# A change to a kernel

A Trainium2 kernel in Tile for eight cores. Each change is traced through the code before it is run; then its result is given, and at the end why.

## The inputs

From the reference program:

~~~python
kernel_name = 'mk_macaron_d1_jaxref_r4_9c28f5'
~~~

The reference program's inputs, by name, type and shape, before any split over the cores:

~~~text
L0_attn_x: bfloat16 [2, 2048, 256]
L0_attn_Wq: bfloat16 [256, 256]
L0_attn_Wk: bfloat16 [256, 256]
L0_attn_Wv: bfloat16 [256, 256]
L0_attn_bv: bfloat16 [256]
L0_attn_Wo: bfloat16 [256, 256]
L0_attn_bo: bfloat16 [256]
L0_ffn_W_fc: bfloat16 [1024, 256]
L0_ffn_W_proj: bfloat16 [256, 1024]
~~~

## The kernel

This version passes the check below.

~~~python
import ml_dtypes
import numpy as np
import concourse.bass as bass
from concourse import mybir
BF = mybir.dt.bfloat16
F32 = mybir.dt.float32
OP = mybir.AluOpType
ACT = mybir.ActivationFunctionType
AX = mybir.AxisListType
GB = 3
E = 256
NF = 1024
EPS = 1e-5
EXP_SCALE = 0.25
def input_shard_spec():
    return {}
def _spike_thresholds():
    beta, thr, steps = 0.9, 1.0, 5
    def count(y):
        m, n = 0.0, 0
        for _ in range(steps):
            reset = 1.0 if m > thr else 0.0
            m = beta * m + y - reset * thr
            n += 1 if m > thr else 0
        return n
    out = []
    for k in range(steps):
        lo, hi = 0.0, 4.0
        for _ in range(200):
            mid = 0.5 * (lo + hi)
            if count(mid) > k:
                hi = mid
            else:
                lo = mid
        out.append(float(lo))
    return out
def _rope_tables():
    h = np.arange(128) % 8
    inv = 1.0 / 10000.0 ** ((2 * h).astype(np.float64) / 16.0)
    tab = np.zeros((8, 128, 2, 2, 128), np.float32)
    for r in range(8):
        for hf in range(2):
            pos = 1024 * hf + 128 * r + np.arange(128)
            ang = (pos[None, :].astype(np.float32) * inv[:, None].astype(np.float32)).astype(np.float64)
            tab[r, :, hf, 0, :] = np.cos(ang)
            tab[r, :, hf, 1, :] = np.sin(ang)
    return tab.reshape(8 * 128, 512)
def kernel(tc, ins, outs):
    nc = tc.nc
    THR = _spike_thresholds()
    x_d, wq_d, wk_d, wv_d = ins["L0_attn_x"], ins["L0_attn_Wq"], ins["L0_attn_Wk"], ins["L0_attn_Wv"]
    bv_d, wo_d, bo_d = ins["L0_attn_bv"], ins["L0_attn_Wo"], ins["L0_attn_bo"]
    wfc_d, wpj_d = ins["L0_ffn_W_fc"], ins["L0_ffn_W_proj"]
    out_d = outs[0]
    rope_d = nc.inline_tensor(_rope_tables(), name="rope_tab")
    ident_d = nc.inline_tensor(np.eye(128).astype(ml_dtypes.bfloat16), name="ident_tab")
    pid = nc.sync.partition_id()
    import contextlib
    es = contextlib.ExitStack()
    with es:
        cst = es.enter_context(tc.tile_pool(name="cst", bufs=1))
        wk = es.enter_context(tc.tile_pool(name="wk", bufs=3))
        pp = es.enter_context(tc.tile_pool(name="pp", bufs=6))
        ps_s = es.enter_context(tc.tile_pool(name="ps_s", bufs=2, space=bass.MemoryType.PSUM))
        ps_a = es.enter_context(tc.tile_pool(name="ps_a", bufs=1, space=bass.MemoryType.PSUM))
        ps_m = es.enter_context(tc.tile_pool(name="ps_m", bufs=7 - 2 * GB, space=bass.MemoryType.PSUM))
        xs = {}
        for b in range(2):
            for hf in range(2):
                xs[b, hf] = cst.tile([128, E], BF, name=f"x_{b}_{hf}")
        def load_x(b, hf):
            nc.sync.dma_start(out=xs[b, hf][:], in_=x_d[b, bass.ds(pid * 128 + 1024 * hf, 128), :])
        ident = cst.tile([128, 128], BF, name="ident")
        wfc = cst.tile([128, 8, E], BF, name="wfc")
        wpj = cst.tile([128, 2, NF], BF, name="wpj")
        wqkv = cst.tile([128, 3, 2, E], BF, name="wqkv")
        rope = cst.tile([128, 2, 2, 128], F32, name="rope")
        wo = cst.tile([128, 2, E], BF, name="wo")
        bvr = cst.tile([1, E], BF, name="bvr")
        bo_t = cst.tile([128, E], BF, name="bo_t")
        bo10 = cst.tile([128, E], F32, name="bo10")
        x10 = {k: cst.tile([128, E], F32, name=f"x10_{k[0]}_{k[1]}") for k in xs}
        nc.scalar.dma_start(out=ident[:], in_=ident_d[:, :])
        nc.scalar.dma_start(out=wfc[:, 0:4, :], in_=wfc_d[0:512, :].rearrange("(t p) e -> p t e", p=128))
        nc.scalar.dma_start(out=wfc[:, 4:8, :], in_=wfc_d[512:1024, :].rearrange("(t p) e -> p t e", p=128))
        nc.scalar.dma_start(out=wpj[:], in_=wpj_d[:, :].rearrange("(t p) e -> p t e", p=128))
        load_x(0, 0)
        load_x(0, 1)
        for i, w in enumerate((wq_d, wk_d, wv_d)):
            nc.sync.dma_start(out=wqkv[:, i, :, :], in_=w[:, :].rearrange("(t p) e -> p t e", p=128))
        nc.sync.dma_start(
            out=rope[:].rearrange("p a b c -> p (a b c)"), in_=rope_d[bass.ds(pid * 128, 128), :]
        )
        nc.sync.dma_start(out=bvr[:], in_=bv_d[:].rearrange("(o e) -> o e", o=1))
        nc.sync.dma_start(out=wo[:], in_=wo_d[:, :].rearrange("(t p) e -> p t e", p=128))
        nc.sync.dma_start(out=bo_t[:], in_=bo_d[:].rearrange("(o e) -> o e", o=1).to_broadcast([128, E]))
        load_x(1, 0)
        load_x(1, 1)
        mhalf = cst.tile([128, 1], F32, name="mhalf")
        nc.gpsimd.memset(mhalf[:], -0.5)
        es.enter_context(tc.manual_schedule())
        full_cols = [0]
        tail = [False]
        LAST = (1, 1)
        qkr, vr, orv, gat = {}, {}, {}, {}
        for b in range(2):
            for hf in range(2):
                qkr[b, hf] = cst.tile([128, 8, 256], BF, name=f"qkr_{b}_{hf}")
                vr[b, hf] = cst.tile([16, 8, 2, 128], BF, name=f"vr_{b}_{hf}")
                if (b, hf) == LAST:
                    for n in range(2):
                        gat[b, hf, n] = cst.tile([64, 8, E], BF, name=f"gat_{b}_{hf}_{n}")
                else:
                    gat[b, hf, 0] = cst.tile([128, 8, E], BF, name=f"gat_{b}_{hf}")
                for c in range(2):
                    orv[b, hf, c] = cst.tile([128, 8, 32], F32, name=f"orv_{b}_{hf}_{c}")
        vaug = {}
        for b in range(2):
            for hf in range(2):
                vaug[b, hf] = cst.tile([128, 8, 2, 32], BF, name=f"vaug_{b}_{hf}")
                nc.gpsimd.memset(vaug[b, hf][:], 1.0)
        for k in qkr:
            nc.vector.memset(qkr[k][:], 0.0)
        shared = [t[:] for g in (qkr, vr, orv, gat) for t in g.values()]
        cc = es.enter_context(
            tc.collective(replica_groups=[list(range(8))], shared_outs=shared, sems=20)
        )
        sem_i = [0]
        def next_sem():
            s = cc.sems[sem_i[0]]
            sem_i[0] += 1
            return s
        front_mode = [0]
        def scratch(dt, cols):
            n = 2048 // (4 if dt == F32 else 2)
            if front_mode[0] is not None:
                front_mode[0] += 1
                if front_mode[0] % 3:
                    return ps_s.tile([128, GB * n], dt, tag="s", name="psb")
            return ps_m.tile([128, n], dt, tag="m", name="pm")
        accs = ps_a.tile([128, 2, 256], F32, tag="acc", name="accs")
        wfcT = cst.tile([128, 2, NF], BF, name="wfcT")
        wpjT = cst.tile([128, 8, E], BF, name="wpjT")
        wqk = cst.tile([128, 2, 2, 2, 128], BF, name="wqk")
        wv = cst.tile([128, 2, 2, 128], BF, name="wv")
        woT = cst.tile([128, 2, E], BF, name="woT")
        woc = cst.tile([128, 2, 2, 128], BF, name="woc")
        bv_t = cst.tile([128, 2], F32, name="bv_t")
        bvp = cst.tile([1, 2, 128], BF, name="bvp")
        one = cst.tile([1, 1], BF, name="one")
        def w_fc(hh):
            ps = scratch(BF, 1024)
            for eh in range(2):
                for f in range(4):
                    o = (eh * 4 + f) * 128
                    nc.tensor.transpose(ps[:, o : o + 128], wfc[:, 4 * hh + f, 128 * eh : 128 * eh + 128], ident[:])
            nc.scalar.copy(wfcT[:, 0, 512 * hh : 512 * hh + 512], ps[:, 0:512])
            nc.vector.tensor_copy(wfcT[:, 1, 512 * hh : 512 * hh + 512], ps[:, 512:1024])
        def w_pj(hh):
            ps = scratch(BF, 1024)
            for f in range(4):
                for dh in range(2):
                    o = (f * 2 + dh) * 128
                    ft = 4 * hh + f
                    nc.tensor.transpose(ps[:, o : o + 128], wpj[:, dh, 128 * ft : 128 * ft + 128], ident[:])
            src = ps[:, 0:1024].rearrange("p (t e) -> p t e", t=4)
            (nc.vector.tensor_copy if hh else nc.scalar.copy)(wpjT[:, 4 * hh : 4 * hh + 4, :], src)
        def w_qkv(i):
            ps = scratch(BF, 512)
            for eh in range(2):
                for hh in range(2):
                    o = (eh * 2 + hh) * 128
                    nc.tensor.transpose(ps[:, o : o + 128], wqkv[:, i, hh, 128 * eh : 128 * eh + 128], ident[:])
            for eh in range(2):
                src = ps[:, eh * 256 : eh * 256 + 256]
                if i < 2:
                    src = src.rearrange("p (S u h two) -> p two u S h", S=8, u=2, two=2)
                    for par in range(2):
                        nc.scalar.copy(wqk[:, i, eh, par, :].rearrange("p (u S h) -> p u S h", u=2, S=8), src[:, par])
                else:
                    nc.scalar.copy(
                        wv[:, eh, :, :].rearrange("p u (S d) -> p u S d", S=8),
                        src.rearrange("p (S u d) -> p u S d", S=8, u=2),
                    )
        def w_bv():
            nc.vector.memset(one[:], 1.0)
            nc.vector.tensor_copy(
                bvp[:].rearrange("p u (S d) -> p u S d", S=8), bvr[:].rearrange("p (S u d) -> p u S d", S=8, u=2)
            )
            ps = scratch(F32, 2)
            for u in range(2):
                nc.tensor.matmul(ps[:, u : u + 1], bvp[:, u, :], one[:], start=True, stop=True)
            nc.vector.tensor_copy(bv_t[:], ps[:, 0:2])
        def w_o():
            wov = wo[:].rearrange("p t (S u d) -> p t u S d", S=8, u=2)
            for t in range(2):
                nc.gpsimd.tensor_copy(woc[:, t, :, :].rearrange("p u (S d) -> p u S d", S=8), wov[:, t])
            yield 1
            ps = scratch(BF, 512)
            for u in range(2):
                for t in range(2):
                    o = (u * 2 + t) * 128
                    nc.tensor.transpose(ps[:, o : o + 128], woc[:, t, u, :], ident[:])
            nc.vector.tensor_copy(woT[:].rearrange("p u e -> p (u e)"), ps[:, 0:512])
        def layer_norm(src, p0, n, out, eps, slack):
            rows = slice(p0, p0 + n)
            st = wk.tile([128, 6], F32, tag="st", name="st")
            mv = wk.tile([128, 2], F32, tag="mv", name="mv")
            rs = wk.tile([128, 2], F32, tag="rs", name="rs")
            xn = wk.tile([128, E], BF, tag="xn", name="xn")
            xnT = wk.tile([128, 2, 128], BF, tag="xnT", name="xnT")
            nc.vector.bn_stats(st[rows], src[rows])
            nc.vector.bn_aggr(mv[rows], st[rows])
            nc.vector.tensor_scalar_add(rs[rows, 0:1], mv[rows, 1:2], eps)
            nc.gpsimd.tensor_tensor(rs[rows, 1:2], rs[rows, 0:1], mhalf[rows], op=OP.pow)
            yield 1.5 if slack else 1
            nc.vector.tensor_scalar(
                xn[rows], src[rows], scalar1=mv[rows, 0:1], scalar2=rs[rows, 1:2], op0=OP.subtract, op1=OP.mult
            )
            if slack and not tail[0]:
                yield 1
            pt = scratch(BF, 256)
            for eh in range(2):
                nc.tensor.transpose(
                    pt[:, 128 * eh : 128 * eh + n], xn[rows, 128 * eh : 128 * eh + 128], ident[rows, rows]
                )
            nc.vector.tensor_copy(
                xnT[:, :, 0:n], pt[:, 0:256].rearrange("p (a b) -> p a b", a=2)[:, :, 0:n]
            )
            out.append(xnT)
            yield 1
        def ffn(xnT, p0, n, resid, dst, idle):
            rows = slice(p0, p0 + n)
            h = wk.tile([128, 8, 128], BF, tag="h", name="h")
            r = wk.tile([128, 8, 128], BF, tag="r", name="r")
            for half in range(2):
                pf = scratch(F32, 512)
                for f4 in range(4):
                    ft = half * 4 + f4
                    for eh in range(2):
                        nc.tensor.matmul(
                            pf[:, f4 * n : f4 * n + n],
                            wfcT[:, eh, 128 * ft : 128 * ft + 128],
                            xnT[:, eh, 0:n],
                            start=eh == 0,
                            stop=eh == 1,
                        )
                full_cols[0] += 8 * n
                rr = r[:, half * 4 : half * 4 + 4, 0:n]
                hh = h[:, half * 4 : half * 4 + 4, 0:n]
                pv = pf[:, 0 : 4 * n].rearrange("p (a b) -> p a b", a=4)
                if idle or tail[0]:
                    nc.scalar.activation(rr, pv, ACT.Relu)
                    nc.vector.tensor_mul(hh, rr, rr)
                else:
                    nc.vector.tensor_scalar_max(rr, pv, 0.0)
                    nc.vector.tensor_mul(hh, rr, rr)
                yield 1
            if not (idle or tail[0]):
                yield 1
            py = scratch(F32, 512)
            for ft in range(8):
                nc.tensor.matmul(
                    py[rows, 0:E], h[:, ft, 0:n], wpjT[:, ft, :], start=ft == 0, stop=ft == 7
                )
                full_cols[0] += E
                if ft == 3 and not (idle or tail[0]):
                    yield -1
            cur = resid
            for t in THR:
                nc.vector.scalar_tensor_tensor(
                    dst[rows], py[rows, 0:E], t, cur[rows], op0=OP.is_gt, op1=OP.add
                )
                cur = dst
            yield 2.5
        x1s = {}
        def stage1(b, hf, front, vfront=False):
            x = xs[b, hf]
            x1 = cst.tile([128, E], F32, name=f"x1_{b}_{hf}")
            o = []
            yield from layer_norm(x, 0, 128, o, EPS, not front)
            yield from ffn(o[0], 0, 128, x10[b, hf], x1, front)
            yield from layer_norm(x1, 0, 128, o, 100.0 * EPS, not front)
            xnT = o[1]
            t1 = wk.tile([128, 2, 2, 128], BF, tag="t1", name="t1")
            t2 = wk.tile([128, 2, 2, 128], BF, tag="t2", name="t2")
            qks = wk.tile([128, 2, 2, 128], BF, tag="qks", name="qks")
            pt = scratch(F32, 512)
            full_cols[0] += 1024
            for par in range(2):
                for i in range(2):
                    c = (par * 2 + i) * 128
                    for eh in range(2):
                        nc.tensor.matmul(
                            pt[:, c : c + 128], wqk[:, i, eh, par, :], xnT[:, eh, :], start=eh == 0, stop=eh == 1
                        )
            for k, tt in enumerate((t1, t2)):
                tab = rope[:, hf, k, :].unsqueeze(1).to_broadcast([128, 4, 128])
                nc.vector.tensor_mul(
                    tt[:].rearrange("p a i t -> p (a i) t"), pt[:, 0:512].rearrange("p (a t) -> p a t", a=4), tab
                )
            nc.vector.tensor_sub(qks[:, 0], t1[:, 0], t2[:, 1])
            nc.vector.tensor_add(qks[:, 1], t1[:, 1], t2[:, 0])
            sem = next_sem()
            inc = 0
            for rep in range(2):
                for u in range(2):
                    g = 32 * (2 * rep + u)
                    inc += cc.remote_dma_broadcast_einops(
                        qkr[b, hf][g : g + 16, :, :],
                        qks[64 * u : 64 * u + 64, :, :, :].rearrange("p a i t -> p a (i t)"),
                        remote_sem=sem,
                        rearrange="R (S h) a f -> S (a h) R f",
                        sizes={"h": 8, "a": 2},
                    )
            yield 1
            pv = scratch(F32, 256)
            vs = wk.tile([128, 2, 128], BF, tag="vs", name="vs")
            for u in range(2):
                for eh in range(2):
                    nc.tensor.matmul(
                        pv[:, u * 128 : u * 128 + 128], wv[:, eh, u, :], xnT[:, eh, :], start=eh == 0, stop=eh == 1
                    )
            for u in range(2):
                if vfront:
                    nc.scalar.activation(
                        vs[:, u, :], pv[:, u * 128 : u * 128 + 128], ACT.Identity, bias=bv_t[:, u : u + 1]
                    )
                else:
                    nc.vector.tensor_scalar_add(vs[:, u, :], pv[:, u * 128 : u * 128 + 128], bv_t[:, u : u + 1])
            inc += cc.remote_dma_broadcast_einops(
                vr[b, hf][:], vs[:], remote_sem=sem, rearrange="R (S d) u f -> S d R u f"
            )
            cc.wait_inc(sem, inc, acquire=[qkr[b, hf][:], vr[b, hf][:]])
            nc.gpsimd.tensor_tensor(x1[:], x1[:], bo10[:], op=OP.add)
            x1s[b, hf] = x1
            yield 3
            pvt = scratch(BF, 256)
            for j in range(8):
                for u in range(2):
                    c = (j * 2 + u) * 16
                    nc.tensor.transpose(pvt[:, c : c + 16], vr[b, hf][0:16, j, u, :], ident[0:16, 0:16])
            nc.vector.tensor_copy(
                vaug[b, hf][:, :, :, 0:16], pvt[:, 0:256].rearrange("p (j u d) -> p j u d", j=8, u=2)
            )
        def stage2(b, hf, ns, idle):
            p0, m = 64 * ns[0], 64 * len(ns)
            onT = wk.tile([128, 2, 128], BF, tag="onT", name="onT")
            for k, n in enumerate(ns):
                ov = orv[b, hf, n][:].rearrange("p (a x) i -> p a x i", x=2)
                rd = wk.tile([128, 4, 32], F32, tag="rd", name="rd")
                nc.vector.reciprocal(rd[:], ov[:, :, 1, :])
                nc.vector.tensor_mul(
                    onT[:, :, 64 * k : 64 * k + 64].rearrange("p u (n i) -> p u n i", n=2),
                    ov[:, :, 0, :].rearrange("p (u n) i -> p u n i", u=2),
                    rd[:].rearrange("p (u n) i -> p u n i", u=2),
                )
                yield 1.5 if k + 1 < len(ns) else (1 if tail[0] else 2)
            rows = slice(p0, p0 + m)
            po = scratch(F32, 256)
            for u in range(2):
                nc.tensor.matmul(po[rows, 0:E], onT[:, u, 0:m], woT[:, u, :], start=u == 0, stop=u == 1)
            x2 = wk.tile([128, E], F32, tag="x2", name="x2")
            nc.vector.scalar_tensor_tensor(
                x2[rows], po[rows, 0:E], 10.0, x1s[b, hf][rows], op0=OP.mult, op1=OP.add
            )
            o = []
            yield from layer_norm(x2, p0, m, o, 100.0 * EPS, not idle)
            ot = wk.tile([128, E], BF, tag="ot", name="ot")
            yield from ffn(o[0], p0, m, x2, x2, idle)
            if idle or tail[0]:
                nc.scalar.mul(ot[rows], x2[rows], 0.1)
            else:
                nc.vector.tensor_scalar_mul(ot[rows], x2[rows], 0.1)
            sem = next_sem()
            key = (b, hf, ns[0])
            inc = cc.remote_dma_broadcast_einops(gat[key][:], ot[rows], remote_sem=sem, repeat="R p f -> S p R f")
            cc.wait_inc(sem, inc, acquire=[gat[key][:]])
            nc.sync.dma_start(
                out=out_d[b, 1024 * hf : 1024 * hf + 1024, :].rearrange("(R p) e -> p R e", p=128)[rows],
                in_=gat[key][:],
            )
        def unit_groups(hf):
            k0 = 8 * hf
            bank = {}
            for u in range(2):
                bank["A", u] = [(k0, u, 0, 0)]
                bank["B", u] = [(k0 + 1, u, 1, 0), (k0 + 7, u, 7, 448)]
                bank["C", u] = [(k0 + 2, u, 2, 0), (k0 + 6, u, 6, 384)]
                bank["D", u] = [(k0 + 3, u, 3, 0), (k0 + 5, u, 5, 320)]
                bank["E", u] = [(k0 + 4, u, 4, 0)]
            dg = [[("A", 0), ("A", 1), ("B", 0)], [("B", 1), ("C", 0), ("C", 1)], [("D", 0), ("D", 1)], [("E", 0), ("E", 1)]]
            groups = [([bank[k] for k in g], True) for g in dg]
            full = [[(kb, u, 0, 0)] for kb in range(8 * hf) for u in range(2)]
            groups += [(full[i : i + GB], False) for i in range(0, len(full), GB)]
            return groups
        KR = 32
        class Unit:
            def __init__(self, k, b, hf, n):
                self.b, self.hf, self.n = b, hf, n
                self.acc = accs[:, k % 2, :]
                self.groups = unit_groups(hf)
                self.first = {0: True, 1: True}
                self.left = [sum(it[1] == u for g, _ in self.groups for bk in g for it in bk) for u in range(2)]
        def scores(un, g, fill):
            sc = ps_s.tile([128, GB * 512], F32, tag="s", name="sc")
            for _ in range(fill):
                nc.tensor.matmul(sc[:, 0:512], ident[:], wfcT[:, 0, 0:512], start=True, stop=True)
            qt = qkr[un.b, un.hf]
            used = set()
            for bi, bank in enumerate(g):
                u = bank[0][1]
                rt = u if u not in used else u + 2
                used.add(rt)
                for kb, _, S0, off in bank:
                    o = bi * 512 + off
                    nc.tensor.matmul(
                        sc[:, o : o + 64 * (8 - S0)],
                        qkr[un.b, kb // 8][32 * rt : 32 * rt + KR, kb % 8, 128:256],
                        qt[32 * rt : 32 * rt + KR, S0:8, 64 * un.n : 64 * un.n + 64],
                        start=True,
                        stop=True,
                    )
            return sc
        def expo(un, g, diag, sc):
            P = pp.tile([128, GB, 512], BF, tag="P", name="P")
            nb = len(g)
            w = 256 if g[0][0][2] == 4 else 512
            nc.scalar.activation(
                P[:, 0:nb, 0:w],
                sc[:].rearrange("p (a c) -> p a c", a=GB)[:, 0:nb, 0:w],
                ACT.Exp,
                scale=EXP_SCALE,
            )
            if diag:
                def mask(v, c):
                    nc.gpsimd.affine_select(
                        out=v, in_=v, pattern=[[0, c], [1, 64]], compare_op=OP.is_ge,
                        fill=0.0, base=64 * un.n, channel_multiplier=-1,
                    )
                mask(P[:, 0:nb, 0:64], nb)
                offs = [(bi, bk[1][3]) for bi, bk in enumerate(g) if len(bk) > 1]
                while offs:
                    bi, o = offs.pop(0)
                    c = 1
                    while offs and offs[0] == (bi + c, o):
                        offs.pop(0)
                        c += 1
                    mask(P[:, bi : bi + c, o : o + 64], c)
            return P
        def pv(un, g, P):
            for bi, bank in enumerate(g):
                for kb, u, S0, off in bank:
                    nS = 8 - S0
                    Pv = P[:, bi, off : off + 64 * nS].rearrange("p (S nh i) -> p nh S i", nh=2, i=32)
                    un.left[u] -= 1
                    for nh in range(2):
                        q = (u * 2 + nh) * 32
                        nc.tensor.matmul(
                            un.acc[q : q + 32, 32 * S0 : 256],
                            vaug[un.b, kb // 8][:, kb % 8, u, :],
                            Pv[:, nh],
                            start=un.first[u],
                            stop=un.left[u] == 0,
                            tile_position=(0, q),
                        )
                    un.first[u] = False
        def send_acc(un):
            os_ = wk.tile([128, 256], F32, tag="os", name="os")
            nc.vector.tensor_copy(os_[:], un.acc)
            sem = next_sem()
            key = (un.b, un.hf, un.n)
            inc = cc.remote_dma_broadcast_einops(
                orv[key][:],
                os_[:].rearrange("p (S i) -> p S i", S=8),
                remote_sem=sem,
                rearrange="R (a d) S i -> S (R d) a i",
                sizes={"a": 8, "d": 16},
            )
            cc.wait_inc(sem, inc, acquire=[orv[key][:]])
        def w_o_job():
            yield from w_o()
        def warm(n):
            for _ in range(n):
                nc.tensor.matmul(
                    accs[:].rearrange("p a b -> p (a b)"), ident[:], wfcT[:, 0, 0:512], start=True, stop=True
                )
        ja = stage1(0, 0, True, True)
        jb = stage1(0, 1, True)
        next(ja)
        w_fc(0)
        w_fc(1)
        next(ja)
        nc.scalar.mul(x10[0, 0][:], xs[0, 0][:], 10.0)
        next(jb)
        next(ja)
        next(jb)
        next(ja)
        w_pj(0)
        w_pj(1)
        next(jb)
        next(ja)
        next(ja)
        w_qkv(0)
        w_qkv(1)
        nc.scalar.mul(x10[0, 1][:], xs[0, 1][:], 10.0)
        next(jb)
        w_qkv(2)
        warm(3)
        next(ja)
        w_bv()
        next(ja)
        nc.scalar.mul(bo10[:], bo_t[:], 10.0)
        nc.scalar.mul(x10[1, 0][:], xs[1, 0][:], 10.0)
        nc.scalar.mul(x10[1, 1][:], xs[1, 1][:], 10.0)
        next(ja)
        warm(4)
        for _ in ja:
            pass
        front_mode[0] = None
        order = [(0, 0, 0), (0, 0, 1), (0, 1, 0), (0, 1, 1), (1, 0, 0), (1, 0, 1), (1, 1, 0), (1, 1, 1)]
        units = [Unit(k, *o) for k, o in enumerate(order)]
        steps = [(un, gi) for un in units for gi in range(len(un.groups))]
        LAG = 3
        FILL = 700
        N = len(steps)
        starts = [
            (0, True, jb),
            (5, False, w_o_job()),
            (6, False, stage1(1, 0, False)),
            (14, False, stage1(1, 1, False)),
            (18, False, stage2(0, 0, [0, 1], False)),
            (31, False, stage2(0, 1, [0, 1], False)),
            (41, False, stage2(1, 0, [0, 1], False)),
            (51, False, stage2(1, 1, [0], False)),
        ]
        jobs = []
        scs, Ps = {}, {}
        def do_scores(i, fill=0):
            un, gi = steps[i]
            scs[i] = scores(un, un.groups[gi][0], fill)
        def do_pv(i):
            un, gi = steps[i]
            pv(un, un.groups[gi][0], Ps.pop(i))
            if gi == len(un.groups) - 1:
                send_acc(un)
        hold = [None]
        def run_jobs(i):
            used = False
            for job in list(jobs):
                ready, pe, gen = job
                if ready > i or (pe and (used or hold[0] not in (None, gen)) and not tail[0]):
                    continue
                used = used or pe
                try:
                    d = next(gen)
                    if pe:
                        hold[0] = gen if d < 0 else None
                    job[0] = i + int(abs(d))
                    job[1] = d == int(d)
                except StopIteration:
                    jobs.remove(job)
                    if pe:
                        hold[0] = None
        do_scores(0)
        for i in range(N):
            un, gi = steps[i]
            g, diag = un.groups[gi]
            if i + 1 < N:
                fill = 0
                if i >= 2:
                    fill = max(0, -(-(FILL - full_cols[0]) // 512))
                full_cols[0] = max(0, full_cols[0] + 512 * fill - FILL)
                do_scores(i + 1, fill)
            Ps[i] = expo(un, g, diag, scs.pop(i))
            if i >= LAG and i % 2:
                do_pv(i - LAG)
                do_pv(i - LAG + 1)
            while starts and starts[0][0] <= i:
                jobs.append([i, starts[0][1], starts.pop(0)[2]])
            run_jobs(i)
        for i in sorted(Ps):
            do_pv(i)
        front_mode[0] = 0
        tail[0] = True
        k = N
        last = [N + 3, False, stage2(1, 1, [1], True)]
        jobs.append(last)
        while jobs:
            run_jobs(k)
            k += 1
~~~

## The check

Each version is built for the chip and then run in the instruction-level simulator with its race detector on. The run must end, and the outputs must be finite and agree with the reference within bounds. A version can fail by a data race, a semaphore race, a deadlock, NaN or inf, wrong values, a read of memory that it has not written, or a refusal by the build. The simulator fills memory that was never written with NaN and refuses most reads of bytes that still belong to an earlier tile. Tile gives a tile its slot at its first write; tiles of one tag take their slots in the order in which the code first writes them, while other ready work may be reordered; a deadlock over slots is found when the kernel is built.

## Change 1, to the kernel above

~~~diff
--- before.py
+++ after.py
@@ -107,10 +107,7 @@
             for hf in range(2):
                 qkr[b, hf] = cst.tile([128, 8, 256], BF, name=f"qkr_{b}_{hf}")
                 vr[b, hf] = cst.tile([16, 8, 2, 128], BF, name=f"vr_{b}_{hf}")
-                if (b, hf) == LAST:
-                    for n in range(2):
-                        gat[b, hf, n] = cst.tile([64, 8, E], BF, name=f"gat_{b}_{hf}_{n}")
-                else:
+                if True:
                     gat[b, hf, 0] = cst.tile([128, 8, E], BF, name=f"gat_{b}_{hf}")
                 for c in range(2):
                     orv[b, hf, c] = cst.tile([128, 8, 32], F32, name=f"orv_{b}_{hf}_{c}")
@@ -490,14 +487,14 @@
         next(ja)
         w_fc(0)
         w_fc(1)
+        w_pj(0)
         next(ja)
         nc.scalar.mul(x10[0, 0][:], xs[0, 0][:], 10.0)
         next(jb)
         next(ja)
+        next(ja)
+        w_pj(1)
         next(jb)
-        next(ja)
-        w_pj(0)
-        w_pj(1)
         next(jb)
         next(ja)
         next(ja)
@@ -514,7 +511,7 @@
         nc.scalar.mul(x10[1, 0][:], xs[1, 0][:], 10.0)
         nc.scalar.mul(x10[1, 1][:], xs[1, 1][:], 10.0)
         next(ja)
-        warm(4)
+        warm(12)
         for _ in ja:
             pass
         front_mode[0] = None
@@ -522,7 +519,7 @@
         units = [Unit(k, *o) for k, o in enumerate(order)]
         steps = [(un, gi) for un in units for gi in range(len(un.groups))]
         LAG = 3
-        FILL = 700
+        FILL = 1000
         N = len(steps)
         starts = [
             (0, True, jb),
@@ -532,7 +529,7 @@
             (18, False, stage2(0, 0, [0, 1], False)),
             (31, False, stage2(0, 1, [0, 1], False)),
             (41, False, stage2(1, 0, [0, 1], False)),
-            (51, False, stage2(1, 1, [0], False)),
+            (52, False, stage2(1, 1, [0, 1], False)),
         ]
         jobs = []
         scs, Ps = {}, {}
@@ -568,7 +565,7 @@
             g, diag = un.groups[gi]
             if i + 1 < N:
                 fill = 0
-                if i >= 2:
+                if True:
                     fill = max(0, -(-(FILL - full_cols[0]) // 512))
                 full_cols[0] = max(0, full_cols[0] + 512 * fill - FILL)
                 do_scores(i + 1, fill)
@@ -584,8 +581,6 @@
         front_mode[0] = 0
         tail[0] = True
         k = N
-        last = [N + 3, False, stage2(1, 1, [1], True)]
-        jobs.append(last)
         while jobs:
             run_jobs(k)
             k += 1
~~~

### Trace

1. The diff, in order.
- Hunk 1: `if True:` gives (1,1) one `gat[1,1,0]` of [128, 8, E] in place of two [64, 8, E] tiles. It touches pool `cst` and the `shared` list.
- Hunk 2: `w_pj(0)` moves up behind `w_fc(1)`, `w_pj(1)` goes behind the fourth `next(ja)`, and one `next(jb)` moves behind it. It touches `wpjT` and scratch tags "s" and "m".
- Hunk 3: `warm(4)` becomes `warm(12)`, on the `accs` bank.
- Hunk 4: `FILL` goes from 700 to 1000.
- Hunk 5: the last start becomes `(52, False, stage2(1, 1, [0, 1], False))`. It touches `orv[1,1,0]`, `orv[1,1,1]` and `gat[1,1,0]`.
- Hunk 6: `if i >= 2` becomes `if True`, so fills may also run at i = 0 and 1.
- Hunk 7: the `last` job for n = 1 after the loop is removed.

2. Hunk 1, names and shapes. Are all keys of `gat` still present? The only stage2 for (1,1) now has `ns = [0, 1]`, so `key = (1, 1, 0)`, which exists. Then p0 = 0, m = 128, `ot[rows]` has 128 rows, and the destination [128, 8, E] matches `repeat="R p f -> S p R f"` as for the other three units. Bytes per partition drop from 2 × 4096 to 4096, so space shrinks.

3. Semaphores. `sems=20` were asked for. The calls to `next_sem` are 4 (stage1), 8 (send_acc) and now 4 (stage2), 16 in all against 17 before. Each message still has its own semaphore.

4. Hunk 2: is `wpjT` complete before its first reader? The yields of `ja` with slack False and idle True are: 1 after pow, 2 after xnT, 3 and 4 after the two fc halves, 5 after py. The new order is ja1, w_fc(0), w_fc(1), w_pj(0), ja2, jb1, ja3, ja4, w_pj(1), jb2, jb3, ja5. The py matmuls read `wpjT[:, ft, :]` for ft 0..7 in ja5. The writers are `wpjT[:, 0:4, :]` in w_pj(0) and `wpjT[:, 4:8, :]` in w_pj(1), both earlier. `x10[0,0]` is written after ja2 and read in ja5; `x10[0,1]` is still written before jb4, and jb's py comes later. ja3 and jb3 read `wfcT`, written before. Closed.

5. Could the new scratch order lock slots? ps_s has 2 slots of 3 banks, ps_m has 7 − 6 = 1 slot, and accs takes one bank: 8 banks. Every front scratch tile is filled and evacuated within one segment: `pf` before `yield 1`, `pt` before its yield, `ps` inside w_pj. With idle True no `yield -1` splits py. So each slot is released by instructions issued before the next taker. Closed.

6. Hunk 3: `warm(12)` writes `accs` with start and stop True. The first `pv` on `accs` uses `start=un.first[u]` = True, which the Trainium skill's PSUM page says clears the bits of the bank on the quadrants written and overwrites. All warms precede that on the same tensor queue, where writes land in issue order by the same page. Only the count of warms changes.

7. Hunks 4 and 6: what do the fills write? At the loop's start `full_cols` holds ja's 2·1024 + 2048 + 1024 = 5120 plus jb's 2048, about 7168. At i = 0 `fill = max(0, ceil((1000 − 7168)/512))` = 0, and likewise at i = 1. Later the most is ceil(1000/512) = 2. They write `sc[:, 0:512]` of the fresh tile before the scores, which use start True in the same bank: in B-type banks the second item starts at another column and both overwrite. `wfcT` and `ident` are ready. Closed.

8. Hunk 5: how long is the schedule? `unit_groups(0)` has 4 diagonal groups and no full ones. `unit_groups(1)` has 4 plus 16 banks in threes, 6 groups, so 10. N = 4·4 + 4·10 = 56. The steps are: units 0–1 at 0..7, units 2–3 at 8..27, units 4–5 at 28..35, unit 6 = (1,1,0) at 36..45, unit 7 = (1,1,1) at 46..55.

9. When does each accumulator go out? `do_pv(i - LAG)` and `do_pv(i - LAG + 1)` run at odd i ≥ 3, and `send_acc` runs only when `gi == len(un.groups) - 1`. Units 0–1: pv(7) at i = 9, with stage2 at 18. Units 2–3: pv(27) at i = 29, start 31. Units 4–5: pv(35) at i = 37, start 41. Unit 6: pv(45) at i = 47, start 52. Unit 7: at i = 55 pv(52) and pv(53) run; pv(54) and pv(55) run only in `for i in sorted(Ps): do_pv(i)` behind the loop, so its send comes there.

10. When does stage2 read unit 7's buffer? At i = 52 the job is appended as [52, False, gen] and `run_jobs(52)` runs it at once. For k = 0 it takes the reciprocal of `orv[1,1,0]`, acquired at i = 47, and ends with `yield 1.5`. Then `job[0] = 52 + int(1.5)` = 53 and `job[1] = 1.5 == 1` is False, so it is not a pe job and neither `used` nor `hold` can delay it.

11. At i = 53 k = 1, n = 1: `nc.vector.reciprocal(rd[:], ov[:, :, 1, :])` and the multiply read `orv[1,1,1]`. Does anything write these bytes earlier? The sole writer is the broadcast in `send_acc(units[7])`, and the sole ordering is its `cc.wait_inc(sem, inc, acquire=[orv[key][:]])`, both issued after i = 55. `orv` has no memset; only `qkr` and `vaug` do. `shared_outs` names the tile but puts no values in it. Pool `cst` has bufs=1 and each tile has its own name, so no earlier contents exist either.

12. Could dependency tracking move the read behind the send? The read comes first in program order, so tracking can only make the later write wait on it, never the reverse; `manual_schedule` is on besides. In the parent the n = 1 half was the `last` job at N + 3, behind the send; hunk 7 removed exactly that. A peer's remote write into `orv[1,1,1]` is also not ordered with this early read by any local wait, so a race is possible beside it.

13. Remaining place: `yield -1` in py and the tail. Only pe jobs take scratch while `hold` is set, and after the loop the few jobs run in list order; nothing there comes before the fault of step 11.

14. Weighing: the read of `orv[1,1,1]` at step 53 precedes this core's own send into it on every schedule, so the fault is certain. The bytes were never written and hold NaN. The race with peers likely comes later. The forecast is a read of never-written memory, with NaN as the neighbouring form.

Verdict before the run: it reads memory that it has not written, or goes out of bounds (chance of passing: 3 in 100).

### Result

The version read memory that it had not written, or went out of bounds.

~~~text
concourse.bass_interp.WorkerFailure: Worker process crashed during simulation: 1 (exit code 1), 2 (exit code 1), 3 (exit code 1), 6 (exit code 1), 8 (exit code 1)
Worker 1 raised RuntimeError: Attempt to read data for sbuf tensor orv_1_1_1_169 (id: 43) accessed memory that's uninitialized
(The other workers' errors are in this exception's `raised`, and on stderr.)
~~~

## Trying a fix

Step 11 found it: the message's `orv_1_1_1` is `orv[1, 1, 1]`, read at step 53 of the schedule before unit 7's send. The suffix 169 and id 43 are likely labels. Starting at 55 puts the second read at k = 56, behind the final `do_pv` loop.

~~~diff
--- before.py
+++ after.py
@@ -530,5 +530,5 @@
             (31, False, stage2(0, 1, [0, 1], False)),
             (41, False, stage2(1, 0, [0, 1], False)),
-            (52, False, stage2(1, 1, [0, 1], False)),
+            (55, False, stage2(1, 1, [0, 1], False)),
         ]
         jobs = []
~~~

At i = 55 the job reads only `orv[1, 1, 0]`, announced at i = 47. Its `yield 1.5` sets 56 = N, so the n = 1 half runs in the `while jobs` loop, after the last send and its `wait_inc`. All later scratch use is then in the tail, with no split `py` and no other job left, since (1,0) ends at 53. Semaphores stay at 16 of 20. A fault hidden in the merged `gat` or the moved front is the small remaining risk. Chance of passing: 92 in 100.

The patched version passed the check.

The run confirms that start 55 cures the fault: the second half comes at k = 56, behind the last `send_acc` and its acquire, by this schedule's step numbers (not run on a chip). One number above is wrong: the (1,0) job ends at step 55, not 53, because jobs ahead of it in the list hold it back at steps 44 and 45. It still ends before k = 56, so no other job is left in the tail. The merged `gat` and job stay. It gives up three steps of head start for the n = 0 half, from 52 to 55. No run tested the front reorder, `warm(12)`, `FILL` or the fills at i = 0 and 1 alone, so none is proven separately.

## Why change 1 failed

The rule that decides: `cc.wait_inc`, called as in this kernel with only `acquire=`, only declares a count and holds no engine. It makes this core's later reads and writes of the acquired buffers wait, so a read issued before it is held by nothing.

The `starts` list kept this order by numbers alone: the three other two-half stage2 jobs start behind both of their sends (18 against 9, 31 against 29, 41 against 37). A chip would be harmed (not run): by the code's order it would normalise whatever lay in SBUF and send wrong output rows.

The trace in hindsight. The forecast was right, and by the real cause. Step 11 decided it, resting on steps 8 to 10. Two asides are false. In step 11, "only `qkr` and `vaug` do" have a memset; `mhalf` and `one` are memset too, which does not touch `orv`. In step 3, "Each message still has its own semaphore": the five broadcasts of one `stage1` share one semaphore, and one `cc.wait_inc` announces their summed `inc`; the counts of 16 and 17 are right. Step 12's possible race with a peer's write is shown by no run; the patched version reads at 56, after the acquire, and so does not have it. The front reorder, `warm(12)` and the new `FILL` stand unchanged in the patched version, which settles those doubts for the check.

To carry over. When two halves of a job are merged and its start is a step number, work out by hand at which step each half first reads its received buffer and at which step the send and its `wait_inc` are issued, including work left for after the loop; an acquire orders only the reads and writes that come later in program order.
